# A change to a kernel

A Trainium2 kernel in raw Bass. Each change is traced through the code before it is run; then its result is given, and at the end why.

## The inputs

From the reference program:

~~~python
kernel_name = 'mk_xattn_ffn_d1_seqx_r4_8b2873'
~~~

The reference program's inputs, by name, type and shape:

~~~text
x: float32 [32, 128, 256]
ctx_768: float32 [32, 128, 192]
L0_xattn_Wq: float32 [256, 256]
L0_xattn_bq: float32 [256]
L0_xattn_Wk: float32 [192, 256]
L0_xattn_bk: float32 [256]
L0_xattn_Wv: float32 [192, 256]
L0_xattn_bv: float32 [256]
L0_xattn_Wo: float32 [256, 256]
L0_xattn_bo: float32 [256]
L0_ffn_clip_x: float32 [1]
L0_ffn_clip_down: float32 [1]
L0_ffn_w_gate: float32 [704, 256]
L0_ffn_w_up: float32 [704, 256]
L0_ffn_w_down: float32 [256, 704]
~~~

## The kernel

This version passes the check below. Parts that the changes do not touch are left out, as marked.

~~~python
from contextlib import ExitStack
import concourse.bass as bass
from concourse import mybir
F32 = mybir.dt.float32
BF16 = mybir.dt.bfloat16
I16 = mybir.dt.int16
ALU = mybir.AluOpType
ACT = mybir.ActivationFunctionType
AX = mybir.AxisListType
P = 128
B, S, C = 32, 128, 256
CK = 192
CK2 = CK - P
H, D = 16, 16
I = 704
M6 = 6
LASTM = I - 5 * P
KC = C // P
CLAMP = 10000.0
QMAX = 127.0
EPS = 1e-5
ROUND = 12582912.0
G = 4
# ... lines 24 to 30 stand in the diff
    def __add__(self, k):
        return Ix(self.c + k, self.i, self.n)
    def __sub__(self, k):
        return self + -k
    @property
    def par(self):
        return self.c % 2
    def there(self):
        return self.i is not None or 0 <= self.c < self.n
    def count(self, per=1, more=1):
        k = per * self.c + more
        return k if self.i is None else self.i * (2 * per) + k
# ... lines 43 to 45 left out
    def of(self, ap, width=1):
        if self.i is None:
            return ap[:, self.c * width:(self.c + 1) * width]
        return ap[:, bass.ds(self.i * (2 * width) + self.c * width, width)]
# ... lines 50 to 52 left out
def wait(eng, sem, value):
    if not isinstance(value, int) or value > 0:
        eng.wait_ge(sem, value)
# ... lines 56 to 63 left out
def xattn_ffn(nc, x, ctxT, Wq, Wk, Wv, Wo, vectors, w_gate, w_up, w_down, consts, out):
    with ExitStack() as stack:
# ... lines 66 to 71 left out
        X = sb("X", [P, B, C])
        consts_sb = sb("consts_sb", [P, P + 4])
        ident = consts_sb[:, 0:P]
# ... lines 75 to 84 left out
        minus_half = sb("minus_half", [P, 1])
        Z = sb("Z", [P, B, C])
        ZMAX = sb("ZMAX", [P, B])
# ... lines 88 to 94 left out
        small = sb("small", [P, 16])
        round_sb = sb("round_sb", [P, 1])
        eps_sb = sb("eps_sb", [P, 1])
        minus_round = sb("minus_round", [P, 1])
        wdrow = sb("wdrow", [P, C])
# ... lines 100 to 102 left out
        HMAX = sb("HMAX", [P, NG, 5])
        HMAX5 = sb("HMAX5", [P, NG // 2])
        ps_s = pb("ps_s", [P, 4, 512])
        ps_g = [pb(f"ps_g{k}", [P, 512]) for k in range(4)]
        BANK_A, BANK_B, BANK_C, BANK_D = ps_g
        ps_o = ps_s[:, 0, :]
        ps_up = (ps_s[:, 1, :], ps_s[:, 2, :], ps_s[:, 3, :])
        ps_gate = (BANK_A, BANK_B)
        ps_t = (BANK_C, BANK_D)
# ... lines 112 to 119 stand in the diff
            "pool_init pool_eps1 pool_rs1 pool_xc xh_done pool_bo pool_attn pool_eps2 pool_rs2 pool_zc z_done "
            "pool_h pool_y "
            "pe_small pe_wT pe_xqT pe_gate pe_up pe_y").split()}
        with ExitStack() as phase_a:
            def sba(name, shape, dt=F32):
                return phase_a.enter_context(nc.sbuf_tensor(name, shape, dt))
            ctx = [sba(f"ctx{k}", [P, 2, S]) for k in range(2)]
            wq = sba("wq", [P, KC, C])
            wk = sba("wk", [P, 2, C])
            wv = sba("wv", [P, 2, C])
            wo = sba("wo", [P, KC, C])
            stats1 = sba("stats1", [P, 6])
            stats2 = sba("stats2", [P, 6])
            mv1 = [sba(f"mv1_{k}", [P, 2]) for k in range(2)]
            mv2 = [sba(f"mv2_{k}", [P, 2]) for k in range(2)]
            vareps1 = sba("vareps1", [P, 1])
            vareps2 = sba("vareps2", [P, 1])
            rstd1 = sba("rstd1", [P, 1])
            rstd2 = sba("rstd2", [P, 1])
# ... lines 139 to 142 left out
            vaug = [sba(f"vaug{k}", [P, H, 32]) for k in range(2)]
            mx = sba("mx", [P, 4, 4])
            mc = sba("mc", [P, 4, 4])
            sp = sba("sp", [P, 4, 512])
# ... lines 147 to 159 left out
        with ExitStack() as phase_b:
# ... lines 161 to 165 left out
            xs16 = [sbb(f"xs16{k}", [P, G, C], I16) for k in range(2)]
            xs = [sbb(f"xs{k}", [P, G, C], BF16) for k in range(2)]
            xqT = [sbb(f"xqT{k}", [P, KC, GT], BF16) for k in range(2)]
# ... lines 169 to 183 left out
        def gate_or_up_load(eng, w_dram, w_sb, landed):
            eng.dma_start(w_sb[:, 0:5, :], w_dram[0:5 * P, :].rearrange("(m p) c -> p m c", p=P)) \
               .then_inc(s[landed], 16)
            for half in (0, LASTM):
                eng.dma_start(w_sb[half:half + LASTM, 5, :], w_dram[5 * P:I, :]) \
                   .then_inc(s[landed], 16)
        def down_load(eng):
            wd = w_down.rearrange("(k p) i -> p k i", p=P)
            eng.dma_start(wd_f[:, :, 0:I], wd).then_inc(s["wd_in"], 16)
# ... lines 193 to 202 stand in the diff
        GP = [(1, 3, 4)] * (NG - 1) + [(1, 3)]
        def up_read(i):
            g, m = divmod(i, 5)
            if m in GP[g]:
                return "act_up", 3 * g + GP[g].index(m) + 1
            return "dve_h", 2 * g + m // 2 + 1
# ... lines 209 to 226 left out
        def _(eng):
# ... lines 228 to 244 left out
            def step(b):
                if b.i is None and b.c < 0:
                    return
                if (b + 6).there():
                    load_x(b + 6)
                if (b + 2).there():
                    load_ctx(b + 2)
# ... lines 252 to 258 left out
            gate_or_up_load(eng, w_up, wu_f, "wu_in")
            load_wo()
            load_x(Ix(4))
            load_x(Ix(5))
            down_load(eng)
            batch_steps(eng, step)
            for g in range(NG):
# ... lines 266 to 275 stand in the diff
                for _ in range(times):
                    eng.matmul(bank[:, :], stationary, moving, start=True, stop=True)
            eng.wait_ge(s["pool_init"], NINIT)
            keep_busy(BANK_A, ones[:, :], vaug[0][:, :, :].rearrange("p h d -> p (h d)"), 2)
            eng.wait_ge(s["consts_in"], 16)
            eng.wait_ge(s["wk_in"], 32)
            eng.wait_ge(s["dve_init"], 3)
            def tenant(b, name, bank):
                chain = TENANTS[bank]
                at, step = [t[0] for t in chain].index(name), b
                while True:
                    at -= 1
                    if at < 0:
                        at, step = len(chain) - 1, step - 1
                        if step.i is None and step.c < BEGIN:
                            return
                    _, offset, emptied, per, nth = chain[at]
                    before = step + offset
                    if step.i is not None or before.there():
                        wait(eng, s[emptied], before.count(per, nth))
                        return
# ... lines 297 to 339 left out
            def project_out(b):
                m = b - 2
                if not m.there():
                    return
                tenant(b, "WO", "B")
                if m.i is None and m.c == 0:
                    eng.wait_ge(s["wo_in"], 128)
                wait(eng, s["dve_at"], m.count())
                for k in range(KC):
                    mm = eng.matmul(BANK_B[:, 0:C], attnT[:, k, :], wo[:, k, :],
                                    start=(k == 0), stop=(k == KC - 1))
                mm.then_inc(s["pe_wo"], 1)
            def scores(b):
                if not b.there():
                    return
                wait(eng, s["act_km"], b.count(2, 2))
                wait(eng, s["act_q"], b.count())
                wait(eng, s["dve_sub"], (b - 1).count(2, 2))
                for c in range(KC):
                    for w in range(4):
                        rows = slice(32 * w, 32 * w + 32)
                        mm = eng.matmul(ps_s[:, w, 2 * c * P:2 * (c + 1) * P], qT[b.par][rows, c, :],
                                        km[b.par][rows, c, :, :].rearrange("p e t -> p (e t)"),
                                        start=True, stop=True)
                mm.then_inc(s["pe_s"], 1)
            def turn_scores(b, m, w, name, at):
                if not m.there():
                    return
                tenant(b, name, at)
                bank = {"B": BANK_B, "C": BANK_C, "D": BANK_D}[at]
                wait(eng, s["dve_sub"], m.count(2, 1 + w // 2))
                for j in range(4):
                    mm = eng.transpose(bank[:, j * P:(j + 1) * P], sp[:, w, j * P:(j + 1) * P], ident[:, :])
                mm.then_inc(s["pe_t"], 1)
            def weigh(b):
                m = b - 1
                if not m.there():
                    return
# ... lines 378 to 390 stand in the diff
                bank, emptied, count = turned(n)
                eng.wait_ge(s[emptied], count)
                for at, (kind, m) in enumerate(WEIGHT_CHUNKS[n]):
                    for k in range(KC):
                        src = wd_q[:, k, m * P:(m + 1) * P] if kind == 2 \
                            else (wg_q, wu_q)[kind][:, m, k * P:(k + 1) * P]
                        mm = eng.transpose(bank[:, (at * KC + k) * P:(at * KC + k + 1) * P], src, ident_bf[:, :])
                mm.then_inc(s["pe_wT"], 1)
            def spread_down_scale():
                eng.wait_ge(s["dve_wscale"], 4)
                for k in range(KC):
                    mm = eng.matmul(ps_t[1][:, k * P:(k + 1) * P], ones[:, :], down_diag[:, k, :],
                                    start=True, stop=True)
                mm.then_inc(s["pe_small"], 1)
            def step(b):
                scores(b)
                turn_scores(b, b - 1, 2, "T2", "B")
                turn_scores(b, b - 1, 3, "T3", "C")
                project_keys(b)
                project_queries(b)
                project_values(b)
                if b.i is None and b.c == 0:
# ... lines 413 to 444 stand in the diff
            def gate_up(g, m):
                i = 5 * g + m
                cols = slice(m * P, m * P + (P if m < 5 else LASTM))
                if m < 5:
                    gate, up = ps_gate[i % 2][:, :], ps_up[i % 3]
# ... lines 450 to 454 left out
                for k in range(KC):
                    mm = eng.matmul(gate, wgT[:, k, cols], xqT[g % 2][:, k, :], start=(k == 0), stop=(k == KC - 1))
                mm.then_inc(s["pe_gate"], 1)
# ... lines 458 to 460 left out
                        eng.wait_ge(s[read], count)
                else:
                    wait(eng, s["dve_hs"], g // 2)
# ... lines 464 to 473 stand in the diff
                        turn_x(g + 1)
            eng.wait_ge(s["act_silu5"], NG // 2)
            keep_busy_between(BANK_C, wgT, 10)
            eng.wait_ge(s["dve_hs"], NG // 2)
            spread_down_scale()
            keep_busy_between(BANK_C, wgT, 5)
            spread_max(eng, 2)
            keep_busy_between(BANK_C, wgT, 6)
            for g in range(NG):
                rows = slice(LASTM * (g % 2), LASTM * (g % 2) + LASTM)
                for half in range(2):
                    eng.wait_ge(s["dve_hq"], half + 1 if g == 0 else g + 2)
                    wait(eng, s["dve_y"], 2 * (g - 2) + half + 1)
                    bank = ps_up[1 + half] if g % 2 else ps_gate[half]
                    for t in range(2):
                        tok = slice((2 * half + t) * P, (2 * half + t + 1) * P)
                        to = bank[:, t * C:(t + 1) * C]
# ... lines 491 to 497 stand in the diff
                                     (wk[:, 0, :], Wk[0:P, :], "wk_in"),
                                     (wk[0:CK2 + 1, 1, :], Wk[P:CK + 1, :], "wk_in"),
                                     (wq[:, :, :], Wq.rearrange("(k p) n -> p k n", p=P), "wq_in"),
# ... lines 501 to 504 left out
            eng.dma_start(wv[:, 0, :], Wv[0:P, :]).then_inc(s["wv_in"], 16)
            eng.dma_start(wv[0:CK2 + 1, 1, :], Wv[P:CK + 1, :]).then_inc(s["wv_in"], 16)
            eng.wait_ge(s["dve_init"], 4)
            def negatives(b, w, bank):
                if b.there():
                    wait(eng, s["pe_t"], b.count(4, w + 1))
                    wait(eng, s["pe_pv"], (b - 1).count())
                    eng.activation(pT[:, w, :], bank[:, :], ACT.Relu, scale=-1.0).then_inc(s["act_neg"], 1)
            def exps(b, half):
                if b.there():
                    ws = slice(2 * half, 2 * half + 2)
                    wait(eng, s["act_neg"], b.count(4, 2 * half + 2))
                    eng.activation(pT[:, ws, :], pT[:, ws, :], ACT.Exp, scale=-1.0).then_inc(s["act_exp"], 1)
            def halves(bank):
                return bank[:, 0:C].rearrange("p (k t) -> p k t", k=KC)
            def step(b):
# ... lines 521 to 539 left out
                if (b + 2).there():
                    wait(eng, s["pe_xt"], (b + 2).count())
                    wait(eng, s["pe_q"], (b + 1).count())
                    eng.copy(xhT[:, :, :], halves(BANK_A)).then_inc(s["act_xt"], 1)
                if b.there():
                    wait(eng, s["pe_v"], b.count())
                    wait(eng, s["pe_pv"], (b - 2).count())
                    eng.copy(vaug[b.par][:, :, 0:D], BANK_C[:, 0:C].rearrange("p (h d) -> p h d", h=H)) \
# ... lines 548 to 560 stand in the diff
            def scale_weights(kind, at):
                eng.wait_ge(s["dve_wscale"], kind + 1)
                src, dst = ((wg_f, wg_i), (wu_f, wu_i), (wd_f, wd_i))[kind]
                if kind == 2:
                    act = eng.activation(dst[:, at // 3, :], src[:, at // 3, :], ACT.Copy,
                                         scale=winv[:, kind, at // 3:at // 3 + 1])
# ... lines 567 to 571 left out
            def copy_weights(n):
                eng.wait_ge(s["pe_wT"], n + 1)
                kind, m = WEIGHT_CHUNKS[n][0]
                chunks = len(WEIGHT_CHUNKS[n])
                src = turned(n)[0][:, 0:chunks * C]
                if kind == 2:
                    dst, src = wdT[:, m:m + chunks, :], src.rearrange("p (m c) -> p m c", m=chunks)
                    eng.copy(dst, src).then_inc(s["act_wT"], 1)
                else:
                    dst = (wgT, wuT)[kind][:, :, m * P:(m + chunks) * P]
                    eng.copy(dst.rearrange("p k (m i) -> p k m i", m=chunks),
                             src.rearrange("p (m k i) -> p k m i", m=chunks, k=KC)).then_inc(s["act_wT"], 1)
            def steps(b):
# ... lines 585 to 594 stand in the diff
                i = 5 * g + m
                eng.wait_ge(s["pe_gate"], M6 * g + m + 1)
                eng.activation(hidden(g, m), ps_gate[i % 2][:, :], ACT.Silu, scale=gate_scale[:, m:m + 1]) \
                   .then_inc(s["act_silu"], 1)
                if m in GP[g]:
# ... lines 600 to 602 left out
                    eng.copy(upc[k][:, :], ps_up[i % 3]).then_inc(s["act_up"], 1)
            eng.activation(small[:, 8:9], round_sb[:, 0:1], ACT.Silu)
            eng.wait_ge(s["dve_scales"], 1)
            round_x(0)
            round_x(1)
            eng.wait_ge(s["dve_scales"], 2)
# ... lines 609 to 634 left out
        def _(eng):
            fills = [(ones[:, :], 1.0), (vaug[0][:, :, :], 1.0), (vaug[1][:, :, :], 1.0),
                     (minus_half[:, :], -0.5), (round_sb[:, :], ROUND), (minus_round[:, :], -ROUND),
                     (eps_sb[:, :], EPS)]
            for dst, value in fills:
                eng.memset(dst, value).then_inc(s["pool_init"], 1)
            eng.wait_ge(s["pool_init"], NINIT)
            def wide(column):
                return column.rearrange("p (o c) -> p o c", o=1).broadcast_to([P, 1, C])
# ... lines 644 to 650 stand in the diff
                       .then_inc(s["pool_eps1"], 1)
                if own_n:
                    wait(eng, s["pe_xt"], (n - 2).count())
                    eng.tensor_tensor(xh[n.par][:, :].rearrange("p (o c) -> p o c", o=1), n.of(X), wide(mv1[n.par][:, 0:1]),
                                      ALU.subtract).then_inc(s["pool_xc"], 1)
                if m.there():
                    wait(eng, s["dve_mv2"], m.count())
                    eng.tensor_tensor(vareps2[:, :], mv2[m.par][:, 1:2], eps_sb[:, :], ALU.add) \
                       .then_inc(s["pool_eps2"], 1)
                if own_m:
                    eng.tensor_tensor(m.of(Z), m.of(X), wide(mv2[m.par][:, 0:1]), ALU.subtract) \
                       .then_inc(s["pool_zc"], 1)
# ... lines 663 to 668 left out
                if m.there():
                    wait(eng, s["pool_eps2"], m.count())
                    eng.tensor_tensor(rstd2[:, :], vareps2[:, :], minus_half[:, :], ALU.pow) \
                       .then_inc(s["pool_rs2"], 1)
                if own_m:
                    wait(eng, s["pool_rs2"], m.count())
                    wait(eng, s["pool_zc"], m.count())
                if own_n:
                    wait(eng, s["pool_rs1"], n.count())
                    wait(eng, s["pool_xc"], (n - 1).count())
                    eng.tensor_tensor(xh[n.par][:, :], xh[n.par][:, :], rstd1[:, 0:1].broadcast_to([P, C]), ALU.mult) \
                       .then_inc(s["xh_done"], 1)
                if own_m:
                    eng.tensor_tensor(m.of(Z), m.of(Z), wide(rstd2[:, 0:1]), ALU.mult).then_inc(s["z_done"], 1)
                if n.there():
                    if n.i is None and n.c == 0:
# ... lines 685 to 697 stand in the diff
                    eng.wait_ge(s["act_up"], 3 * g + k + 1)
                    eng.tensor_tensor(hidden(g, m), hidden(g, m), upc[k][:, :], ALU.mult).then_inc(s["pool_h"], 1)
            for g in range(NG):
                eng.wait_ge(s["dve_y"], 2 * g + 1)
                yb = y[g % 2][0][:, :, :]
                eng.tensor_tensor(yb, yb, X[:, G * g:G * g + 2, :], ALU.add).then_inc(s["pool_y"], 1)
        @block.vector
        def _(eng):
            eng.wait_ge(s["consts_in"], 16)
            eng.tensor_copy(ident_bf[:, :], ident[:, :]).then_inc(s["dve_init"], 1)
            for k in range(2):
                eng.memset(ctx[k][CK2:CK2 + 1, 1, :], 1.0).then_inc(s["dve_init"], 1)
            eng.tensor_tensor(evenodd[:, :], headmask[:, 0:2], headmask[:, 2:4], ALU.add).then_inc(s["dve_init"], 1)
            def row_max(b):
                if b.there():
                    wait(eng, s["pe_s"], b.count())
                    eng.tensor_reduce(mx[:, :, :], ps_s[:, :, :].rearrange("p w (j t) -> p w j t", j=4),
                                      AX.X, ALU.max).then_inc(s["dve_max"], 1)
            def clamp_max(b):
                if b.there():
                    wait(eng, s["dve_max"], b.count())
                    eng.tensor_scalar(mc[:, :, :], mx[:, :, :], CLAMP, -CLAMP, ALU.min, ALU.max) \
                       .then_inc(s["dve_m"], 1)
            def shift(b, half):
                if b.there():
                    ws = slice(2 * half, 2 * half + 2)
                    wait(eng, s["dve_m"], b.count())
                    wait(eng, s["pe_t"], (b - 1).count(4, 2 * half + 2))
                    m = mc[:, ws, :].rearrange("p w (j o) -> p (w j) o", o=1).broadcast_to([P, 8, P])
                    eng.scalar_tensor_tensor(
                        out=sp[:, ws, :].rearrange("p w (j t) -> p (w j) t", j=4),
                        in0=ps_s[:, ws, :].rearrange("p w (j t) -> p (w j) t", j=4),
                        scalar=-CLAMP, in1=m, op0=ALU.max, op1=ALU.subtract).then_inc(s["dve_sub"], 1)
# ... lines 731 to 764 left out
            def turn_heads(m):
                if not m.there():
                    return
                wait(eng, s["pe_pv"], m.count())
                wait(eng, s["pool_attn"], (m - 1).count())
                eng.transpose(o32[:, :, :].rearrange("p h r -> p (h r)"), BANK_A[:, :]).then_inc(s["dve_o"], 1)
                wait(eng, s["dve_o"], m.count())
                eng.reciprocal(rc[:, :], o32[:, :, D]).then_inc(s["dve_rc"], 1)
            def turn_back(m):
                if not m.there():
                    return
                wait(eng, s["pool_attn"], m.count())
                wait(eng, s["pe_wo"], (m - 1).count())
                eng.transpose(attnT[:, :, :].rearrange("p k t -> p (k t)"),
                              attn[:, :, :].rearrange("p h d -> p (h d)")).then_inc(s["dve_at"], 1)
            def normalise(to, rows, mv, rstd, finished):
                eng.tensor_scalar(to, rows, mv[:, 0:1], rstd[:, 0:1], ALU.subtract, ALU.mult) \
                   .then_inc(s[finished], 1)
            def step(b):
# ... lines 784 to 803 left out
                if n.there():
                    wait(eng, s[f"x{n.par}_in"], n.pair_count(16, 16))
                    wait(eng, s["dve_mv1"], (n - 1).count())
                if m.there():
                    wait(eng, s["pe_wo"], m.count())
                    wait(eng, s["pool_bo"], m.count())
                    xb = m.of(X)
                    eng.tensor_tensor(xb, BANK_B[:, 0:C].rearrange("p (o c) -> p o c", o=1), xb, ALU.add) \
                       .then_inc(s["dve_x1"], 1)
                if m.there():
                    wait(eng, s["dve_x1"], m.count())
                    wait(eng, s["dve_mv2"], (m - 1).count())
                if (b - 4).there():
                    wait(eng, s["z_done"], (b - 4).count())
                    eng.tensor_reduce((b - 4).of(ZMAX), (b - 4).of(Z), AX.X, ALU.max,
                                      apply_absolute_value=True).then_inc(s["dve_zmax"], 1)
                if m.there():
                    eng.bn_stats(stats2[:, :].rearrange("p (o c) -> p o c", o=1), m.of(X)).then_inc(s["dve_st2"], 1)
# ... lines 822 to 830 stand in the diff
                eng.tensor_copy(dst[:, :, :], src[:, :, :]).then_inc(s["dve_wq"], 1)
            def steps(b):
                step(b)
                if b.i is None and b.c in MAXIMA:
                    weight_max(*MAXIMA[b.c])
                if b.i is None and b.c in ROUNDED:
                    whole_weights(ROUNDED[b.c])
                if b.i is None and b.c == 3:
                    eng.wait_ge(s["act_misc"], 1)
# ... lines 840 to 847 stand in the diff
            eng.wait_ge(s["pe_small"], 2)
            small_step(eng.tensor_scalar(small[:, 2:3], ps_o[:, 384:385], sigq[:, 0:1], None, ALU.mult))
            eng.reciprocal(small[:, 3:4], small[:, 2:3]).then_inc(s["dve_scales"], 1)
            small_step(eng.tensor_scalar(gate_scale[:, :], wscale[:, 0, :], small[:, 2:3], None, ALU.mult))
# ... lines 852 to 865 stand in the diff
            def largest(g, m):
                if g < 0:
                    return
                if m < 5:
                    done, count = multiplied(g, m)
                    eng.wait_ge(s[done], count)
                    to = HMAX[:, g, m:m + 1]
                else:
                    eng.wait_ge(s["dve_hs"], g // 2 + 1)
                    to = HMAX5[:, g // 2:g // 2 + 1]
                eng.tensor_reduce(to, hidden(g, m), AX.X, ALU.max, apply_absolute_value=True) \
                   .then_inc(s["dve_hmax"], 1)
# ... lines 878 to 881 left out
                eng.tensor_tensor(hidden(g, m), ps_up[i % 3], hidden(g, m), ALU.mult).then_inc(s["dve_h"], 1)
# ... lines 883 to 886 left out
                    eng.tensor_tensor(hidden(g, 5), ps_t[1][:, :], hidden(g, 5), ALU.mult).then_inc(s["dve_hs"], 1)
# ... lines 888 to 920 left out
            eng.tensor_reduce(small[:, 0:1], hs[:, :], AX.X, ALU.max).then_inc(s["dve_part"], 1)
            eng.wait_ge(s["pe_small"], 4)
            eng.tensor_reduce(small[0:1, 1:2], ps_o[0:1, 256:256 + P], AX.X, ALU.max).then_inc(s["dve_part"], 1)
# ... lines 924 to 926 left out
            eng.tensor_scalar(hs[:, :], up_scale[:, :], small[:, 5:6], None, ALU.mult).then_inc(s["dve_scales"], 1)
# ... lines 928 to 932 left out
            def first_group(half):
                tok = slice(half * GT // 2, (half + 1) * GT // 2)
                for m in (3, 4, 5):
                    to = h16[0][:, m, tok] if m < 5 else h165[:, tok]
                    eng.tensor_scalar(to, hidden(0, m)[:, tok], hs[:, m:m + 1], None, ALU.mult) \
                       .then_inc(s["dve_h16"], 1)
                eng.wait_ge(s["act_h1"], half + 1)
                eng.wait_ge(s["dve_h16"], 3 * half + 3)
                clip_h(0, tok)
            def scale_y(g, half):
                row = one(wdrow[:, :]).broadcast_to([P, 2, C])
                bank = ps_up[1 + half] if g % 2 else ps_gate[half][:, :]
                eng.wait_ge(s["pe_y"], 2 * g + half + 1)
                wait(eng, s[f"out{g % 2}_done"], 32 * (g // 2))
                eng.tensor_tensor(y[g % 2][half][:, :, :], bank.rearrange("p (b c) -> p b c", b=2), row, ALU.mult) \
                   .then_inc(s["dve_y"], 1)
            eng.wait_ge(s["dve_scales"], 3)
            for half in range(2):
                first_group(half)
            small_step(eng.tensor_scalar(wdrow[:, :], ps_t[1][:, 0:C], small[:, 4:5], None, ALU.mult))
            for g in range(NG):
                if g + 1 < NG:
# ... lines 955 to 965 stand in the diff
    import numpy as np
    import concourse.bacc as bacc
    from concourse.bass_utils import run_bass_kernel_spmd
    consts = np.zeros((P, P + 4), np.float32)
# ... lines 970 to 997 left out
~~~

## The check

Each version is built for the chip and then run in the instruction-level simulator with its race detector on. The run must end, and the outputs must be finite and agree with the reference within bounds. A version can fail by a data race, a semaphore race, a deadlock, NaN or inf, wrong values, a read of memory that it has not written, or a refusal by the build. The simulator fills memory that was never written with NaN and refuses most reads of bytes that still belong to an earlier tile. The race detector takes semaphore waits and drains, with what follows from them, as order. Queue order serves between TensorE's matmuls and transposes, except in the row-tile case below; on another engine it does not order a compute instruction's write after an earlier compute instruction's read, whatever the distance. It also counts as data races, when nothing orders them, two engines on one PSUM bank and 32-partition quadrant, reads included; two matmuls from different row tiles of one tiling mode into one bank and quadrant; and two Pool instructions in which different Q7 cores both read or both write the same 16 partitions, the cores being counted from each operand's start partition. A wait on an engine's compute instruction covers its earlier compute instructions. Most reads of SBUF or PSUM bytes last written under another tensor's name are refused, padding included.

## Change 1, to the kernel above

~~~diff
--- before.py
+++ after.py
@@ -24,7 +24,8 @@
 GT = G * P
 NG = B // G
 FIRST, LAST = 20, 25
-BEGIN, END = -6, B + 4
+LATE = B - 1
+BEGIN, END = -6, B - 1
 class Ix:
     def __init__(self, c, i=None, n=B):
         self.c, self.i, self.n = c, i, n
@@ -112,8 +113,8 @@
         s = {n: sem(n) for n in (
             "consts_in vectors_in wk_in wq_in wv_in wo_in ctx0_in ctx1_in x0_in x1_in wg_in wu_in wd_in out0_done out1_done "
             "pe_s pe_t pe_pv pe_k pe_xt pe_v pe_q pe_wo "
-            "dve_init dve_max dve_m dve_sub dve_o dve_rc dve_at dve_x1 dve_st1 dve_st2 dve_mv1 dve_mv2 "
-            "dve_zmax dve_small dve_w dve_wmax dve_wscale dve_wq dve_part dve_scales dve_xc dve_h dve_hs dve_hmax dve_h16 "
+            "dve_init dve_max dve_m dve_sub dve_o dve_rc dve_at dve_at31 dve_x1 dve_st1 dve_st2 dve_mv1 dve_mv2 "
+            "dve_zmax dve_small dve_w dve_neg dve_wmax dve_wscale dve_wq dve_part dve_scales dve_xc dve_h dve_hs dve_hmax dve_h16 "
             "dve_hq dve_y dve_xqT dve_res "
             "act_exp act_neg act_km act_xt act_v act_q act_misc act_w16 act_wT act_xr act_silu act_silu5 "
             "act_up act_h1 "
@@ -193,10 +194,17 @@
             eng.dma_start(wd_f[:, :, I:I + LASTM], wd[:, :, 5 * P:I]).then_inc(s["wd_in"], 16)
         WEIGHT_CHUNKS = [[(kind, m) for m in ms] for kind in range(3) for ms in ((0, 1, 2, 3), (4, 5))]
         def turned(n):
-            bank, emptied, count = ((ps_s[:, 1, :], "dve_sub", 2 * B), (ps_s[:, 2, :], "dve_sub", 2 * B),
-                                    (ps_s[:, 3, :], "dve_sub", 2 * B), (BANK_D[:, :], "act_neg", 4 * B - 2),
-                                    (BANK_C[:, :], "act_neg", 4 * B), (ps_s[:, 1, :], "act_wT", 1))[n]
+            bank, emptied, count = ((ps_s[:, 2, :], "dve_sub", 2 * B), (ps_s[:, 3, :], "dve_sub", 2 * B),
+                                    (BANK_D[:, :], "act_neg", 4 * LATE + 2), (ps_s[:, 1, :], "dve_neg", 1),
+                                    (ps_s[:, 2, :], "act_wT", 1), (ps_s[:, 3, :], "act_wT", 2))[n]
             return bank.bitcast(BF16), emptied, count
+        def late_pT(w):
+            home = wg_f[:, 2 * w:2 * w + 2, :] if w < 3 else wu_f[:, 0:2, :]
+            return home.rearrange("p m c -> p (m c)")
+        late_o = sp[:, 0, :].rearrange("p (h r) -> p h r", h=H)
+        late_attn = sp[:, 1, 0:C].rearrange("p (h d) -> p h d", h=H)
+        late_attnT = sp[:, 1, C:2 * C].rearrange("p (k t) -> p k t", k=KC)
+        late_rc = mx[:, :, :].rearrange("p w j -> p (w j)")
         MAXIMA = {1 + k: (k // 6, k % 6) for k in range(18)}
         SCALED = {7: (0, 0), 8: (0, 3), 13: (1, 0), 14: (1, 3), 19: (2, 0), 26: (2, 3)}
         ROUNDED = {9: 0, 15: 1, 27: 2}
@@ -266,10 +274,15 @@
                 for half in range(2):
                     eng.wait_ge(s[("pool_y", "dve_res")[half]], g + 1)
                     at = G * g + 2 * half
+                    if (g, half) == (NG - 1, 1):
+                        break
                     eng.dma_start(out[at:at + 2].rearrange("o t c -> t o c"),
                                   y[g % 2][half][:, :, :]).then_inc(s[f"out{g % 2}_done"], 16)
+            for t in range(2):
+                eng.wait_ge(s["dve_res"], NG + t)
+                eng.dma_start(out[B - 2 + t], y[(NG - 1) % 2][1][:, t, :]).then_inc(s[f"out{(NG - 1) % 2}_done"], 16)
             for par in range(2):
-                eng.wait_ge(s[f"out{par}_done"], 32 * (NG // 2))
+                eng.wait_ge(s[f"out{par}_done"], 32 * (NG // 2) + 16 * par)
         @block.tensor
         def _(eng):
             def keep_busy(bank, stationary, moving, times):
@@ -378,13 +391,15 @@
                 tenant(b, "PV", "A")
                 wait(eng, s["act_v"], m.count())
                 wait(eng, s["act_exp"], m.count(2, 2))
+                weigh_tiles(m, range(4), [pT[:, w, :] for w in range(4)]).then_inc(s["pe_pv"], 1)
+            def weigh_tiles(m, tiles, source):
                 strips = BANK_A[:, :].rearrange("p (k n v t) -> p k v n t", k=2, n=4, v=2)
-                for w in range(4):
+                for w in tiles:
                     for j in range(4):
                         mm = eng.matmul(strips[32 * j:32 * j + 32, w // 2, w % 2], vaug[m.par][:, head(w, j), :],
-                                        pT[:, w, j * P:(j + 1) * P].rearrange("p (n t) -> p n t", n=4),
+                                        source[w][:, j * P:(j + 1) * P].rearrange("p (n t) -> p n t", n=4),
                                         start=True, stop=True)
-                mm.then_inc(s["pe_pv"], 1)
+                return mm
             def turn_weights(n):
                 kind = WEIGHT_CHUNKS[n][0][0]
                 eng.wait_ge(s["dve_wq"], kind + 1)
@@ -413,32 +428,72 @@
                     keep_busy(BANK_A, ones[:, :], wq[:, :, :].rearrange("p k c -> p (k c)"), 1)
                 turn_rows(b)
                 project_out(b)
-                if b.i is None and b.c == B:
-                    turn_weights(0)
                 weigh(b)
-                if b.i is None and b.c == B:
-                    turn_weights(1)
-                    turn_weights(2)
-                    turn_weights(3)
-                if b.i is None and b.c == B + 1:
-                    turn_weights(4)
-                    turn_weights(5)
                 turn_scores(b, b, 0, "T0", "C")
                 turn_scores(b, b, 1, "T1", "D")
+            def turn_late(w, bank):
+                for j in range(4):
+                    mm = eng.transpose(bank[:, j * P:(j + 1) * P], sp[:, w, j * P:(j + 1) * P], ident[:, :])
+                mm.then_inc(s["pe_t"], 1)
+            def last_batches():
+                b, prev = Ix(LATE), Ix(LATE - 1)
+                late = [late_pT(w) for w in range(4)]
+                scores(b)
+                eng.wait_ge(s["act_neg"], prev.count(4, 2))
+                eng.matmul(BANK_D[:, 0:C], ctx[b.par][:, 0, :], wv[:, 0, :], start=True, stop=False)
+                eng.matmul(BANK_D[:, 0:C], ctx[b.par][0:CK2 + 1, 1, :], wv[0:CK2 + 1, 1, :],
+                           start=False, stop=True).then_inc(s["pe_v"], 1)
+                turn_scores(b, prev, 2, "T2", "B")
+                turn_scores(b, prev, 3, "T3", "C")
+                tenant(b, "PV", "A")
+                eng.wait_ge(s["act_v"], prev.count())
+                eng.wait_ge(s["act_exp"], prev.count(2, 1))
+                weigh_tiles(prev, (0, 1), [pT[:, w, :] for w in range(4)])
+                project_out(b)
+                eng.wait_ge(s["act_exp"], prev.count(2, 2))
+                weigh_tiles(prev, (2, 3), [pT[:, w, :] for w in range(4)]).then_inc(s["pe_pv"], 1)
+                eng.wait_ge(s["act_neg"], prev.count(4, 4))
+                eng.wait_ge(s["dve_sub"], b.count(2, 1))
+                turn_late(0, BANK_C)
+                eng.wait_ge(s["act_v"], b.count())
+                turn_late(1, BANK_D)
+                eng.wait_ge(s["dve_sub"], b.count(2, 2))
+                turn_late(2, ps_s[:, 0, :])
+                turn_late(3, ps_s[:, 1, :])
+                turn_weights(0)
+                eng.wait_ge(s["dve_o"], prev.count())
+                eng.wait_ge(s["act_exp"], b.count(2, 1))
+                weigh_tiles(b, (0, 1), late).then_inc(s["pe_pv"], 1)
+                turn_weights(1)
+                eng.wait_ge(s["act_exp"], b.count(2, 2))
+                weigh_tiles(b, (2,), late)
+                eng.wait_ge(s["act_exp"], b.count(2, 3))
+                weigh_tiles(b, (3,), late).then_inc(s["pe_pv"], 1)
+                turn_weights(2)
+                project_out(b + 1)
+                eng.wait_ge(s["act_neg"], b.count(4, 1))
+                for k in range(KC):
+                    eng.wait_ge(s["dve_at"], b.count(1, 1 + k))
+                    mm = eng.matmul(BANK_C[:, 0:C], late_attnT[:, k, :], wo[:, k, :],
+                                    start=(k == 0), stop=(k == KC - 1))
+                mm.then_inc(s["pe_wo"], 1)
+                for n in (3, 4, 5):
+                    turn_weights(n)
             batch_steps(eng, step)
+            last_batches()
             def keep_busy_between(bank, w, times):
                 keep_busy(bank, w[:, 1, 0:P], w[:, 0:2, 0:C], times)
             keep_busy_between(BANK_A, wg_q, 8)
             spread_max(eng, 0)
             keep_busy_between(BANK_A, wg_q, 6)
-            def turn_x(g):
+            def turn_x(g, tiles=range(G)):
                 if g == NG:
                     return
                 bank = ps_o.bitcast(BF16)
-                eng.wait_ge(s["dve_xc"], g + 1)
-                wait(eng, s["dve_xqT"], g)
+                eng.wait_ge(s["dve_xc"], g + 2 if g else 1 + tiles[0] // 2)
+                wait(eng, s["dve_xqT"], g + 1 if g else 0)
                 for k in range(KC):
-                    for t in range(G):
+                    for t in tiles:
                         mm = eng.transpose(bank[:, k * GT + t * P:k * GT + (t + 1) * P],
                                            xs[g % 2][:, t, k * P:(k + 1) * P], ident_bf[:, :])
                 mm.then_inc(s["pe_xqT"], 1)
@@ -464,10 +519,11 @@
                 for k in range(KC):
                     mm = eng.matmul(up, wuT[:, k, cols], xqT[g % 2][:, k, :], start=(k == 0), stop=(k == KC - 1))
                 mm.then_inc(s["pe_up"], 1)
-            turn_x(0)
+            turn_x(0, (0, 1))
+            turn_x(0, (2, 3))
             eng.wait_ge(s["act_wT"], 6)
             for g in range(NG):
-                eng.wait_ge(s["dve_xqT"], g + 1)
+                eng.wait_ge(s["dve_xqT"], g + 2)
                 for m in range(M6):
                     gate_up(g, m)
                     if m == 1:
@@ -491,7 +547,8 @@
                         for m in range(5):
                             eng.matmul(to, hq[g % 2][:, m, tok], wdT[:, m, :], start=(m == 0), stop=False)
                         mm = eng.matmul(to, hq5[rows, tok], wdT[rows, 5, :], start=False, stop=True)
-                    mm.then_inc(s["pe_y"], 1)
+                        if t == 1 or (g, half) == (NG - 1, 1):
+                            mm.then_inc(s["pe_y"], 1)
         @block.scalar
         def _(eng):
             for dst, src, landed in ((consts_sb[:, :], consts, "consts_in"),
@@ -548,13 +605,6 @@
                        .then_inc(s["act_v"], 1)
                 if b.i is None and b.c in SCALED:
                     scale_weights(*SCALED[b.c])
-                if b.i is None and b.c == B:
-                    eng.activation(small[:, 8:9], round_sb[:, 0:1], ACT.Silu)
-                    for piece in (0, 1, 2, 3):
-                        copy_weights(piece)
-                if b.i is None and b.c == B + 1:
-                    for piece in (4, 5):
-                        copy_weights(piece)
                 negatives(b, 0, BANK_C)
                 negatives(b, 1, BANK_D)
                 exps(b, 0)
@@ -585,10 +635,39 @@
                 step(b)
                 if b.i is None and b.c == 2:
                     eng.activation(clip_exp[:, :], clip_sb[:, :], ACT.Exp, scale=-1.0).then_inc(s["act_misc"], 1)
+            def last_batches():
+                b, prev = Ix(LATE), Ix(LATE - 1)
+                eng.wait_ge(s["pe_v"], b.count())
+                eng.wait_ge(s["pe_pv"], (prev - 1).count())
+                eng.copy(vaug[b.par][:, :, 0:D], BANK_D[:, 0:C].rearrange("p (h d) -> p h d", h=H)) \
+                   .then_inc(s["act_v"], 1)
+                negatives(prev, 2, BANK_B)
+                negatives(prev, 3, BANK_C)
+                exps(prev, 1)
+                for w, bank in ((0, BANK_C), (1, BANK_D)):
+                    eng.wait_ge(s["pe_t"], b.count(4, w + 1))
+                    eng.activation(late_pT(w), bank[:, :], ACT.Relu, scale=-1.0).then_inc(s["act_neg"], 1)
+                eng.wait_ge(s["act_neg"], b.count(4, 2))
+                both = wg_f[:, 0:4, :]
+                eng.activation(both, both, ACT.Exp, scale=-1.0).then_inc(s["act_exp"], 1)
+                eng.wait_ge(s["pe_t"], b.count(4, 3))
+                eng.activation(late_pT(2), ps_s[:, 0, :], ACT.Relu, scale=-1.0).then_inc(s["act_neg"], 1)
+                eng.wait_ge(s["act_neg"], b.count(4, 3))
+                eng.activation(late_pT(2), late_pT(2), ACT.Exp, scale=-1.0).then_inc(s["act_exp"], 1)
+                eng.wait_ge(s["dve_neg"], 1)
+                eng.activation(late_pT(3), late_pT(3), ACT.Exp, scale=-1.0).then_inc(s["act_exp"], 1)
+                eng.activation(small[:, 8:9], round_sb[:, 0:1], ACT.Silu)
+                for piece in range(6):
+                    copy_weights(piece)
             batch_steps(eng, steps)
+            last_batches()
             def round_x(g):
-                if g < NG:
-                    wait(eng, s["dve_xc"], g - 1)
+                if g == 0:
+                    for half in range(2):
+                        eng.activation(xs16[0][:, 2 * half:2 * half + 2, :], Z[:, 2 * half:2 * half + 2, :], ACT.Copy,
+                                       scale=small[:, 3:4]).then_inc(s["act_xr"], 1)
+                elif g < NG:
+                    wait(eng, s["dve_xc"], g if g > 1 else 0)
                     eng.activation(xs16[g % 2][:, :, :], group(Z, g), ACT.Copy, scale=small[:, 3:4]) \
                        .then_inc(s["act_xr"], 1)
             def silu(g, m):
@@ -644,7 +723,7 @@
             def step(b):
                 n, m = b + 3, b - 3
                 own_n = n.there() and (n.i is not None or n.c > 0)
-                own_m = m.there() and (m.i is not None or m.c < B - 1)
+                own_m = m.there() and (m.i is not None or m.c < B - 2)
                 if n.there():
                     wait(eng, s["dve_mv1"], n.count())
                     eng.tensor_tensor(vareps1[:, :], mv1[n.par][:, 1:2], eps_sb[:, :], ALU.add) \
@@ -685,13 +764,22 @@
                         eng.wait_ge(s["vectors_in"], 16)
                         eng.wait_ge(s["xh_done"], 1)
                     eng.tensor_tensor(n.of(X), n.of(X), bo_sb[:, :, :], ALU.add).then_inc(s["pool_bo"], 1)
-                if (b - 1).there():
+                if (b - 1).there() and (b.i is not None or b.c < B):
                     last = b - 1
                     wait(eng, s["dve_rc"], last.count())
                     wait(eng, s["dve_at"], (last - 1).count())
                     inv = rc[:, :].rearrange("p (h o) -> p h o", o=1).broadcast_to([P, H, D])
                     eng.tensor_tensor(attn[:, :, :], o32[:, :, 0:D], inv, ALU.mult).then_inc(s["pool_attn"], 1)
             batch_steps(eng, step)
+            step(Ix(LATE))
+            step(Ix(B))
+            for m, vareps, rstd in ((B - 2, vareps2, rstd2), (B - 1, vareps1, rstd1)):
+                eng.wait_ge(s["dve_mv2"], m + 1)
+                eng.tensor_tensor(vareps[:, :], mv2[m % 2][:, 1:2], eps_sb[:, :], ALU.add).then_inc(s["pool_eps2"], 1)
+                eng.wait_ge(s["pool_eps2"], m + 1)
+                if m == B - 2:
+                    eng.wait_ge(s["z_done"], m)
+                eng.tensor_tensor(rstd[:, :], vareps[:, :], minus_half[:, :], ALU.pow).then_inc(s["pool_rs2"], 1)
             for g in range(NG):
                 for k, m in enumerate(GP[g]):
                     eng.wait_ge(s["act_silu"], 5 * g + m + 1)
@@ -822,9 +910,6 @@
                 turn_heads(b - 1)
                 if n.there():
                     eng.bn_stats(stats1[:, :].rearrange("p (o c) -> p o c", o=1), n.of(X)).then_inc(s["dve_st1"], 1)
-                if b.i is None and b.c == B + 2:
-                    eng.wait_ge(s["pool_rs2"], B)
-                    normalise(Z[:, B - 1, :], X[:, B - 1, :], mv2[(B - 1) % 2], rstd2, "z_done")
             def whole_weights(n):
                 eng.wait_ge(s["act_w16"], n + 1)
                 src, dst = ((wg_i, wg_q), (wu_i, wu_q), (wd_i, wd_q))[n]
@@ -840,8 +925,73 @@
                     small_step(eng.tensor_scalar(clip_exp[:, :], clip_exp[:, :], 1.0, None, ALU.add))
                     small_step(eng.reciprocal(sigq[:, :], clip_exp[:, :]))
                     small_step(eng.tensor_scalar(sigq[:, :], sigq[:, :], 1.0 / QMAX, None, ALU.mult))
+            def residual(m, bank):
+                wait(eng, s["pe_wo"], m.count())
+                wait(eng, s["pool_bo"], m.count())
+                xb = m.of(X)
+                eng.tensor_tensor(xb, bank[:, 0:C].rearrange("p (o c) -> p o c", o=1), xb, ALU.add) \
+                   .then_inc(s["dve_x1"], 1)
+            def statistics(m):
+                eng.wait_ge(s["dve_x1"], m.count())
+                eng.wait_ge(s["dve_mv2"], (m - 1).count())
+                eng.bn_stats(stats2[:, :].rearrange("p (o c) -> p o c", o=1), m.of(X)).then_inc(s["dve_st2"], 1)
+            def moments(m):
+                eng.wait_ge(s["dve_st2"], m.count())
+                eng.wait_ge(s["pool_zc"], min(m.c - 1, B - 2))
+                eng.wait_ge(s["pool_eps2"], m.c - 1)
+                eng.bn_aggr(mv2[m.par][:, :], stats2[:, :]).then_inc(s["dve_mv2"], 1)
+            def largest_z(m, n=1):
+                eng.tensor_reduce(ZMAX[:, m.c:m.c + n], Z[:, m.c:m.c + n, :], AX.X, ALU.max,
+                                  apply_absolute_value=True).then_inc(s["dve_zmax"], 1)
+            def last_batches():
+                b, prev, before = Ix(LATE), Ix(LATE - 1), Ix(LATE - 2)
+                row_max(b)
+                clamp_max(b)
+                moments(before - 1)
+                turn_back(before)
+                shift(b, 0)
+                shift(b, 1)
+                residual(before, BANK_B)
+                statistics(before)
+                turn_heads(prev)
+                eng.wait_ge(s["pe_t"], b.count(4, 4))
+                eng.tensor_scalar(late_pT(3), ps_s[:, 1, :], -1.0, 0.0, ALU.mult, ALU.max).then_inc(s["dve_neg"], 1)
+                moments(before)
+                turn_back(prev)
+                for half in range(2):
+                    hs_, cols = slice(8 * half, 8 * half + 8), slice(C * half, C * half + C)
+                    k = slice(half, half + 1)
+                    eng.wait_ge(s["pe_pv"], b.count(1, 1 + half))
+                    eng.transpose(late_o[:, hs_, :].rearrange("p h r -> p (h r)"), BANK_A[:, cols]) \
+                       .then_inc(s["dve_o"], 1)
+                    eng.wait_ge(s["dve_o"], b.count(1, 1 + half))
+                    eng.reciprocal(late_rc[:, hs_], late_o[:, hs_, D]).then_inc(s["dve_rc"], 1)
+                    eng.wait_ge(s["dve_rc"], b.count(1, 1 + half))
+                    inv = late_rc[:, hs_].rearrange("p (h o) -> p h o", o=1).broadcast_to([P, 8, D])
+                    eng.tensor_tensor(late_attn[:, hs_, :], late_o[:, hs_, 0:D], inv, ALU.mult) \
+                       .then_inc(s["dve_at31"], 1)
+                    eng.wait_ge(s["dve_at31"], 1 + half)
+                    eng.transpose(late_attnT[:, k, :].rearrange("p k t -> p (k t)"),
+                                  late_attn[:, hs_, :].rearrange("p h d -> p (h d)")).then_inc(s["dve_at"], 1)
+                residual(prev, BANK_B)
+                statistics(prev)
+                residual(b, BANK_C)
+                moments(prev)
+                statistics(b)
+                eng.wait_ge(s["z_done"], LATE - 3)
+                largest_z(before - 2)
+                moments(b)
+                eng.wait_ge(s["z_done"], LATE - 1)
+                largest_z(before - 1, 2)
+                eng.wait_ge(s["pool_rs2"], prev.count())
+                normalise(Z[:, prev.c, :], X[:, prev.c, :], mv2[prev.par], rstd2, "z_done")
+                eng.wait_ge(s["pool_rs2"], b.count())
+                normalise(Z[:, b.c, :], X[:, b.c, :], mv2[b.par], rstd1, "z_done")
+                eng.wait_ge(s["z_done"], B)
+                largest_z(prev, 2)
             batch_steps(eng, steps)
-            eng.wait_ge(s["dve_zmax"], B)
+            last_batches()
+            eng.wait_ge(s["dve_zmax"], B - 2)
             eng.tensor_reduce(small[:, 0:1], ZMAX[:, :], AX.X, ALU.max).then_inc(s["dve_part"], 1)
             eng.wait_ge(s["pe_small"], 1)
             eng.tensor_reduce(small[0:1, 1:2], ps_o[0:1, 256:256 + P], AX.X, ALU.max).then_inc(s["dve_part"], 1)
@@ -852,14 +1002,26 @@
             eng.tensor_scalar(up_scale[:, :], wscale[:, 1, :], small[:, 2:3], None, ALU.mult) \
                .then_inc(s["dve_scales"], 1)
             def clip_x(g):
-                if g < NG:
-                    eng.wait_ge(s["act_xr"], g + 1)
-                    wait(eng, s["pe_xqT"], g - 1)
+                if g == 0:
+                    for half in range(2):
+                        bs = slice(2 * half, 2 * half + 2)
+                        eng.wait_ge(s["act_xr"], half + 1)
+                        eng.tensor_scalar(xs[0][:, bs, :], xs16[0][:, bs, :], QMAX, -QMAX - 1,
+                                          ALU.min, ALU.max).then_inc(s["dve_xc"], 1)
+                elif g < NG:
+                    eng.wait_ge(s["act_xr"], g + 2)
+                    wait(eng, s["pe_xqT"], g if g > 1 else 0)
                     eng.tensor_scalar(xs[g % 2][:, :, :], xs16[g % 2][:, :, :], QMAX, -QMAX - 1,
                                       ALU.min, ALU.max).then_inc(s["dve_xc"], 1)
             def copy_xT(g):
-                if g < NG:
-                    eng.wait_ge(s["pe_xqT"], g + 1)
+                if g == 0:
+                    turned_x = ps_o.bitcast(BF16).rearrange("p (k t) -> p k t", k=KC)
+                    for half in range(2):
+                        cols = slice(2 * P * half, 2 * P * half + 2 * P)
+                        eng.wait_ge(s["pe_xqT"], half + 1)
+                        eng.tensor_copy(xqT[0][:, :, cols], turned_x[:, :, cols]).then_inc(s["dve_xqT"], 1)
+                elif g < NG:
+                    eng.wait_ge(s["pe_xqT"], g + 2)
                     wait(eng, s["pe_up"], M6 * (g - 1))
                     eng.tensor_copy(xqT[g % 2][:, :, :].rearrange("p k t -> p (k t)"), ps_o.bitcast(BF16)) \
                        .then_inc(s["dve_xqT"], 1)
@@ -955,11 +1117,19 @@
                     eng.wait_ge(s["act_h1"], g + 3)
                     wait(eng, s["pe_y"], 2 * g)
                     clip_h(g + 1, slice(0, GT))
-                for half in range(2):
-                    scale_y(g, half)
-                eng.wait_ge(s["dve_y"], 2 * g + 2)
-                yb = y[g % 2][1][:, :, :]
-                eng.tensor_tensor(yb, yb, X[:, G * g + 2:G * g + 4, :], ALU.add).then_inc(s["dve_res"], 1)
+                scale_y(g, 0)
+                if g < NG - 1:
+                    scale_y(g, 1)
+                    eng.wait_ge(s["dve_y"], 2 * g + 2)
+                    yb = y[g % 2][1][:, :, :]
+                    eng.tensor_tensor(yb, yb, X[:, G * g + 2:G * g + 4, :], ALU.add).then_inc(s["dve_res"], 1)
+            for t in range(2):
+                g = NG - 1
+                eng.wait_ge(s["pe_y"], 2 * NG + t)
+                yb = y[g % 2][1][:, t, :]
+                eng.tensor_tensor(yb, ps_up[2][:, t * C:(t + 1) * C], wdrow[:, :], ALU.mult).then_inc(s["dve_y"], 1)
+                eng.wait_ge(s["dve_y"], 2 * NG + t)
+                eng.tensor_tensor(yb, yb, X[:, B - 2 + t, :], ALU.add).then_inc(s["dve_res"], 1)
 def kernel(x, ctx_768, L0_xattn_Wq, L0_xattn_bq, L0_xattn_Wk, L0_xattn_bk, L0_xattn_Wv, L0_xattn_bv,
            L0_xattn_Wo, L0_xattn_bo, L0_ffn_clip_x, L0_ffn_clip_down, L0_ffn_w_gate, L0_ffn_w_up,
            L0_ffn_w_down):
~~~

### Trace

**Step 1. The hunks in order.**
- Constants: `LATE = 31`, and `END` goes from 36 to 31.
- Semaphores: `dve_at31` and `dve_neg` are added.
- `turned(n)`: weight turns move to `ps_s` banks 2, 3, BANK_D, then `ps_s` 1, 2, 3. Aliases `late_pT` (over `wg_f`, `wu_f`), `late_o`, `late_attn`, `late_attnT` (over `sp`) and `late_rc` (over `mx`) are added.
- Sync: the last half group is stored as two DMAs.
- PE: `weigh_tiles` is split out, `last_batches` is added, and `turn_x(0)` is done in halves. `pe_xqT`/`dve_xqT` counts move by one.
- PE: one extra `pe_y` increment in the last half.
- ACT: `last_batches` is added, and group 0 `round_x` is halved.
- Pool: `own_m` stops below 30, steps 31 and 32 are explicit, and an eps/rstd tail is added.
- DVE: the old normalise goes, and `last_batches`, halved `clip_x`/`copy_xT` and a per-token tail are added.

**Step 2. Where the loop stops.** The helper `batch_steps` is left out. With the old `END = 36`, the last needed step was b=35 (`b - 4` = 31), so the end is exclusive and the new loop stops after b=30. Pool then calls `step(Ix(31))` and `step(Ix(32))`, which agrees.

**Step 3. PE and ACT entry.** `scores(31)` waits for `dve_sub` 62. The V product for 31 writes BANK_D after `act_neg` 122, which is T1 of batch 30 emptied. ACT waits for `pe_v` 32 and `pe_pv` 30 and copies into `vaug[1]`, last read by PV(29), giving `act_v` 32. T2 and T3 of batch 30 raise `pe_t` to 123 and 124, and ACT raises `act_neg` to 123 and 124 and `act_exp` to 62. PE's PV(30) needs `act_exp` 61 and then 62, and raises `pe_pv` once, to 31. That closes without a cycle.

**Step 4. DVE entry.** Is `moments(28)` fed? It waits for `dve_st2` 29, `pool_zc` 27 and `pool_eps2` 27, all from steps up to 30. `turn_back(29)` waits for `pool_attn` 30 (Pool step 30) and `pe_wo` 29. The shifts wait for `pe_t` 122 and 124. `residual(29)` waits for `pe_wo` 30, from `project_out(31)`, which needs `dve_at` 30, already issued. `turn_heads(30)` waits for `pe_pv` 31. `moments(31)` needs `pool_zc` min(30, 30) = 30, and Pool subtracts batches 0 to 29, so 30 increments exist. No deadlock appears.

**Step 5. Late transposes.** `turn_late(0, BANK_C)` follows `act_neg` 124 and `dve_sub` 63; `turn_late(1, BANK_D)` follows `act_v` 32. Tiles 2 and 3 go to `ps_s` banks 0 and 1 after `dve_sub` 64. `pe_t` goes 125 to 128. ACT reads C, D and bank 0. DVE reads bank 1 after `eng.wait_ge(s["pe_t"], b.count(4, 4))`, which is 128. `turn_weights(3)` reuses bank 1 after `dve_neg` 1. `turn_weights(0)` uses bank 2 and `turn_weights(1)` bank 3, both after `dve_sub` 64. Those banks close.

**Step 6. Aliases.** `late_pT(0..2)` covers `wg_f` m 0 to 5, whose scaling reads ended by batch 8. `late_pT(3)` covers `wu_f` m 0 and 1, scaled by ACT at batch 14 and covered by DVE's `act_w16` wait in `whole_weights`. `late_o` and `late_attn` overwrite `sp` 0 and 1 after `pe_t` 128, past PE's reads. `late_rc` follows `clamp_max(31)`, with `dve_o` waits between. Each is written by the late code before it is read.

**Step 7. BANK_A in the two late halves.** PE runs:

`eng.wait_ge(s["dve_o"], prev.count())` (31)
`eng.wait_ge(s["act_exp"], b.count(2, 1))` (63)
`weigh_tiles(b, (0, 1), late).then_inc(s["pe_pv"], 1)` (to 32)
`turn_weights(1)`
`eng.wait_ge(s["act_exp"], b.count(2, 2))` (64)
`weigh_tiles(b, (2,), late)`
`eng.wait_ge(s["act_exp"], b.count(2, 3))` (65)
`weigh_tiles(b, (3,), late).then_inc(s["pe_pv"], 1)` (to 33)

In `strips`, the index `w // 2` picks the column half: tiles 0 and 1 fill columns 0 to 255 and tiles 2 and 3 fill 256 to 511. BANK_A is `[P, 512]` F32, which is exactly one 2 KiB bank. The rows `32 * j:32 * j + 32` cover all four quadrants.

DVE, half 0: `eng.wait_ge(s["pe_pv"], b.count(1, 1 + half))` is `pe_pv` 32, then `eng.transpose(late_o[:, hs_, :]..., BANK_A[:, cols])` reads columns 0 to 255 of all partitions.

Does anything hold tile 2 until that read is over? The read raises `dve_o` to 32. PE's only wait on `dve_o` in this part is for 31, which is `turn_heads(30)`. `turn_weights(1)` waits for `dve_wq` 1 and `dve_sub` 64, both earlier than the read. `act_exp` 64 comes from ACT after `pe_t` 127 and `act_neg` 127, with no DVE instruction past the shifts. `act_exp` 65 adds `dve_neg` 1, but DVE raises that before the half 0 transpose. None of these orders the read first.

Does anything hold the DVE read until tiles 2 and 3 are over? `pe_pv` 32 is raised by the last matmul of tile 1. DVE's preceding waits are `turn_back(30)` on `pool_attn` 31 and `pe_wo` 30, and Pool's attn(30) depends on `dve_rc` 31. `pe_wo` 31 comes only after tile 3 and is not awaited here. So the read and the writes of tiles 2 and 3 are unordered both ways.

Disjoint columns do not help. The Trainium skill's page "PSUM — Partial Sum Buffer" says that TensorE writing and VectorE reading one bank and quadrant together is a collision even at disjoint columns, and that the guard must be by bank and quadrant. The checker's rule is the same. This is a data race.

**Step 8. BANK_A, half 1.** DVE waits for `pe_pv` 33, after tile 3. Nothing else writes BANK_A until the later `keep_busy_between(BANK_A, wg_q, 8)`. Before that, PE waits for `dve_at` 33, which follows both reads. That half closes.

**Step 9. Banks B and C.** `project_out(32)` writes BANK_B for batch 30. The chain in `TENANTS` is left out, but the `dve_at` 31 wait is on `turn_back(30)`, issued after `residual(29)` on DVE, so it covers that read. The last output product writes BANK_C after `act_neg` 125. `residual(31, BANK_C)` waits for `pe_wo` 32. `late_attnT` chunk k is awaited with `dve_at` 32 and 33, which match the two transposes.

**Step 10. The remaining tails.** Group 0 makes two increments each of `act_xr`, `dve_xc`, `pe_xqT` and `dve_xqT`, and group g then waits for g+2, as printed. `out1_done` gets 7 halves plus 2 tokens, 16·9 = 144, equal to `32 * 4 + 16`. `pe_y` reaches 17, and the token waits are 16 and 17. `dve_res` reaches 9, with waits 8 and 9. For t=0 in the last half, DVE waits for `pe_y` 16 and reads `ps_up[2]` (`ps_s` bank 3), while PE writes token 1's columns of the same bank (`bank = ps_up[1 + half]`, g odd) with no wait between. That is a second unordered bank pair of the same kind, met later.

**Step 11. Weighing.** No cycle, missing write or wrong count was found before the late PV. The first fault is BANK_A: DVE's half 0 transpose after `pe_pv` 32 against PE's tiles 2 and 3, with no order on any schedule. The last group's token split repeats it in `ps_s` bank 3. The forecast is a data race through a PSUM bank conflict.

Verdict before the run: it fails with a data race (chance of passing: 4 in 100).

### Result

The version failed with a data race.

~~~text
PsumBankConflict: PSUM bank conflict (core 0): PE WRITE(ps_g0) and the earlier DVE READ(ps_g0) both use PSUM bank 4, partitions 0-31, and nothing orders them: the earlier instruction is DVE instruction #442 and engine PE is only synchronized with DVE instructions through #437.
Prior Instruction I-6181 : DVE StreamTranspose wait:S[pe_pv]>=32 out=[dt.float32@sp_set:[[2048, 128], [1, 256]]] in=[dt.float32@ps_g0_set:[[512, 128], [1, 256]]]  update:S[dve_o]++1
Current Instruction I-2521 :  PE Matmult wait:S[act_exp]>=64 out=[dt.float32@ps_g0_set+256:[[512, 32], [64, 4], [1, 32]]] in=[dt.float32@wg_f_set+1024:[[1536, 128], [1, 128]], dt.float32@vaug1_set+128:[[512, 128], [1, 32]]] start_tensor_calc=True stop_tensor_calc=True tile_size=(128, 32) tile_position=(0, 0) 
  F
~~~

## Trying a fix

Step 7 found this: DVE #442, waiting for `pe_pv` 32, reads `ps_g0` (BANK_A); PE's tile 2, waiting for `act_exp` 64, knows DVE only through #437. Step 10's token split repeats the slip in `ps_s` bank 3; `turn_x(0, (2, 3))` repeats it against `copy_xT(0)`.

~~~diff
--- before.py
+++ after.py
@@ -467,4 +467,5 @@
                 turn_weights(1)
                 eng.wait_ge(s["act_exp"], b.count(2, 2))
+                eng.wait_ge(s["dve_o"], b.count())
                 weigh_tiles(b, (2,), late)
                 eng.wait_ge(s["act_exp"], b.count(2, 3))
@@ -492,5 +493,5 @@
                 bank = ps_o.bitcast(BF16)
                 eng.wait_ge(s["dve_xc"], g + 2 if g else 1 + tiles[0] // 2)
-                wait(eng, s["dve_xqT"], g + 1 if g else 0)
+                wait(eng, s["dve_xqT"], g + 1 if g else tiles[0] // 2)
                 for k in range(KC):
                     for t in tiles:
@@ -545,4 +546,6 @@
                         tok = slice((2 * half + t) * P, (2 * half + t + 1) * P)
                         to = bank[:, t * C:(t + 1) * C]
+                        if (g, half, t) == (NG - 1, 1, 1):
+                            eng.wait_ge(s["dve_y"], 2 * NG)
                         for m in range(5):
                             eng.matmul(to, hq[g % 2][:, m, tok], wdT[:, m, :], start=(m == 0), stop=False)
~~~

Each second PE half now waits for DVE's read of the first: `dve_o` 32, `dve_xqT` 1 and `dve_y` 16. Each awaited read needs only the earlier PE signal (`pe_pv` 32, `pe_xqT` 1, `pe_y` 16), so no printed cycle arises. No increment is added and no count moves. The remaining risk is a later fault hidden by the first, or a left-out call order around `copy_xT(0)`; passing is likely. Chance of passing: 83 in 100.

The patched version passed the check.

The run confirms the three waits together: no conflict is left in the simulator (the patched version was not run on a chip). The patch cures the fault; no hunk was tested alone. It gives up the overlap of PE's second half with DVE's read of the first, and keeps the split. In the forecast, "needs only the earlier PE signal" is too strong: the half 0 transpose also stands behind `turn_back(30)`, which waits for `pool_attn` 31.

## Why change 1 failed

The rule that decides the case is that of the skill's PSUM page and of the check: accesses of two engines are guarded per bank and quadrant, so disjoint columns do not help. Before the change, `pe_pv` was raised once, after all four tiles, so DVE could not start while PE still had tiles of that batch to write.

A chip would be harmed when the accesses overlap: the PSUM page gives `PSUM_COLLISION`, status 1004, and mostly wrong data for the reader (not run).

The trace in hindsight. Step 7 decided it, and it holds. Step 6 puts the scaling of `wu_f` m 0 and 1 at batch 14, while `SCALED` has `(1, 0)` at 13 and `(1, 3)` at 14; the lines that take those slices are left out, and nothing rests on this. Step 10 is incomplete: it counts group 0's increments but never tests the bank. `turn_x(0, (2, 3))` waited for `dve_xc` 2 and for no `dve_xqT`, and wrote `ps_o` while `copy_xT(0)` could read it after `pe_xqT` 1. The patched version adds the wait for `dve_xqT` 1. It also closes step 10's token fault in `ps_up[2]`, by a wait for `dve_y` 16. The failing run showed only the BANK_A pair, so the other two rest on the code. Steps 2 and 9 touch left-out lines, `batch_steps` and `TENANTS`; step 9 closes BANK_B by the `dve_at` 31 wait instead.

To carry over. When one completion signal for a PSUM bank is split so that a reader on another engine starts on the first half, check that the second half's TensorE writes, transposes included, either wait for that read or go to another bank or to other 32-partition quadrants, since disjoint columns give no protection. Do this at every place the change splits, here three.
